# Attention query shifts written into the query strips by DMA, with double-buffered queries and one ordering stretch per set

A Trainium2 kernel in raw Bass, reviewed for correctness before it was run.

## The reference

~~~python
import numpy as np
import jax
import jax.numpy as jnp
def _softmax(x, axis=-1):
    return jax.nn.softmax(x, axis=axis)
def _gelu(x):
    return jax.nn.gelu(x, approximate=True)
def _silu(x):
    return jax.nn.silu(x)
def _sigmoid(x):
    return jax.nn.sigmoid(x)
def _layernorm(x, axis=-1, eps=1e-05):
    m = jnp.mean(x, axis=axis, keepdims=True)
    v = jnp.var(x, axis=axis, keepdims=True)
    return (x - m) / jnp.sqrt(v + eps)
def _scatter_add(tgt, idx, src, axis=0):
    return tgt.at[idx].add(src)
def _segment_sum(src, seg, n):
    return jax.ops.segment_sum(src, seg, n)
kernel_name = 'mk_macaron_d1_jaxref_r8_e9f776'
def setup_inputs(seed: int=0):
    np.random.seed(seed)
    _w = jnp.asarray
    def _L0_attn_setup():
        import jax, jax.numpy as jnp
        import numpy as np
        DILATION_RATE = 4
        SEGMENT_SIZE = 64
        key = jax.random.key(seed)
        x = jax.random.normal(key, (4, 1024, 128), dtype=jnp.float32)
        return {'x': x}
    _L0_attn_in = _L0_attn_setup()
    def _L0_ffn_setup():
        import jax, jax.numpy as jnp
        import numpy as np
        B, S, D, H, E, K, F = (1, 128, 128, 16, 8, 2, 512)
        def layernorm(x, g, b, eps=1e-05):
            m = x.mean(-1, keepdims=True)
            v = ((x - m) ** 2).mean(-1, keepdims=True)
            return (x - m) * jax.lax.rsqrt(v + eps) * g + b
        key = jax.random.key(seed)
        ks = jax.random.split(key, 8)
        n = lambda k, shape, sc: jax.random.normal(k, shape, dtype=jnp.float32) * sc
        return {'x': n(ks[0], (B, S, D), 1.0), 'w_qkv': n(ks[1], (D, 3 * D), D ** (-0.5)), 'w_o': n(ks[2], (D, D), D ** (-0.5)), 'g1': jnp.ones((D,), jnp.float32), 'b1': jnp.zeros((D,), jnp.float32), 'wg': n(ks[3], (D, E), D ** (-0.5)), 'w1': n(ks[4], (E, D, F), D ** (-0.5)), 'bb1': jnp.zeros((E, F), jnp.float32), 'w2': n(ks[5], (E, F, D), F ** (-0.5)), 'bb2': jnp.zeros((E, D), jnp.float32), 'g2': jnp.ones((D,), jnp.float32), 'b2': jnp.zeros((D,), jnp.float32)}
    _L0_ffn_in = _L0_ffn_setup()
    _d = {'L0_attn_x': _L0_attn_in['x'], 'L0_ffn_w_qkv': _L0_ffn_in['w_qkv'], 'L0_ffn_w_o': _L0_ffn_in['w_o'], 'L0_ffn_g1': _L0_ffn_in['g1'], 'L0_ffn_b1': _L0_ffn_in['b1'], 'L0_ffn_wg': _L0_ffn_in['wg'], 'L0_ffn_w1': _L0_ffn_in['w1'], 'L0_ffn_bb1': _L0_ffn_in['bb1'], 'L0_ffn_w2': _L0_ffn_in['w2'], 'L0_ffn_bb2': _L0_ffn_in['bb2'], 'L0_ffn_g2': _L0_ffn_in['g2'], 'L0_ffn_b2': _L0_ffn_in['b2']}
    _x0 = _d['L0_attn_x']
    _d['L0_attn_x'] = jax.random.normal(jax.random.fold_in(jax.random.key(seed), 1), (16, 256, 128), dtype=_x0.dtype)
    del _x0
    return _d
def reference(L0_attn_x, L0_ffn_w_qkv, L0_ffn_w_o, L0_ffn_g1, L0_ffn_b1, L0_ffn_wg, L0_ffn_w1, L0_ffn_bb1, L0_ffn_w2, L0_ffn_bb2, L0_ffn_g2, L0_ffn_b2):
    def _L0_attn_ref(x):
        import jax, jax.numpy as jnp
        import numpy as np
        DILATION_RATE = 4
        SEGMENT_SIZE = 64
        r, seg = (DILATION_RATE, SEGMENT_SIZE)
        B, S, D = x.shape
        n = S // r
        g = n // seg
        scale = 1.0 / jnp.sqrt(jnp.asarray(D, dtype=x.dtype))
        xs = x.reshape(B, g, seg, r, D)
        scores = jnp.einsum('bgqrd,bgkrd->brgqk', xs, xs) * scale
        probs = jax.nn.softmax(scores, axis=-1)
        out = jnp.einsum('brgqk,bgkrd->bgqrd', probs, xs)
        return out.reshape(B, S, D) / r
    def _L0_ffn_ref(x, w_qkv, w_o, g1, b1, wg, w1, bb1, w2, bb2, g2, b2):
        import jax, jax.numpy as jnp
        import numpy as np
        B, S, D, H, E, K, F = (1, 128, 128, 16, 8, 2, 512)
        def layernorm(x, g, b, eps=1e-05):
            m = x.mean(-1, keepdims=True)
            v = ((x - m) ** 2).mean(-1, keepdims=True)
            return (x - m) * jax.lax.rsqrt(v + eps) * g + b
        b, s, d = x.shape
        hd = d // H
        qkv = x @ w_qkv
        q, k, v = jnp.split(qkv, 3, axis=-1)
        to_heads = lambda t: t.reshape(b, s, H, hd).transpose(0, 2, 1, 3)
        q, k, v = (to_heads(q), to_heads(k), to_heads(v))
        scores = jnp.einsum('bhqd,bhkd->bhqk', q, k) / jnp.sqrt(jnp.float32(hd))
        causal = jnp.tril(jnp.ones((s, s), bool))
        scores = jnp.where(causal, scores, jnp.finfo(scores.dtype).min)
        attn = jax.nn.softmax(scores, axis=-1)
        o = jnp.einsum('bhqk,bhkd->bhqd', attn, v)
        o = o.transpose(0, 2, 1, 3).reshape(b, s, d) @ w_o
        h = layernorm(x + o, g1, b1)
        probs = jax.nn.softmax(h @ wg, axis=-1)
        topv, topi = jax.lax.top_k(probs, K)
        topv = topv / topv.sum(-1, keepdims=True)
        w = (topv[..., None] * jax.nn.one_hot(topi, E, dtype=h.dtype)).sum(-2)
        h1 = jax.nn.gelu(jnp.einsum('bsd,edf->ebsf', h, w1) + bb1[:, None, None, :])
        y = jnp.einsum('ebsf,efd->ebsd', h1, w2) + bb2[:, None, None, :]
        moe = jnp.einsum('ebsd,bse->bsd', y, w)
        return layernorm(h + moe, g2, b2)
    x = L0_attn_x
    x = x + 0.5 * _L0_ffn_ref(_layernorm(x, axis=-1), L0_ffn_w_qkv, L0_ffn_w_o, L0_ffn_g1, L0_ffn_b1, L0_ffn_wg, L0_ffn_w1, L0_ffn_bb1, L0_ffn_w2, L0_ffn_bb2, L0_ffn_g2, L0_ffn_b2)
    x = x + _L0_attn_ref(_layernorm(x, axis=-1))
    x = x + 0.5 * _L0_ffn_ref(_layernorm(x, axis=-1), L0_ffn_w_qkv, L0_ffn_w_o, L0_ffn_g1, L0_ffn_b1, L0_ffn_wg, L0_ffn_w1, L0_ffn_bb1, L0_ffn_w2, L0_ffn_bb2, L0_ffn_g2, L0_ffn_b2)
    return x
_drawn_inputs = setup_inputs
def setup_inputs(seed=0):
    import zlib
    import numpy as np
    out = dict(_drawn_inputs(seed))
    spreads = {'L0_ffn_g1': (1.0, 0.2),
     'L0_ffn_b1': (0.0, 0.1),
     'L0_ffn_bb1': (0.0, 0.303),
     'L0_ffn_bb2': (0.0, 0.1),
     'L0_ffn_g2': (1.0, 0.2),
     'L0_ffn_b2': (0.0, 0.1)}
    factors = {}
    for name, (base, spread) in spreads.items():
        noise = np.random.default_rng([zlib.crc32(name.encode()), seed]).standard_normal(out[name].shape)
        drawn = base * np.exp(spread * noise) if base else spread * noise
        out[name] = jnp.asarray(drawn.astype(out[name].dtype))
    for name, factor in factors.items():
        out[name] = (out[name] * factor).astype(out[name].dtype)
    return out
~~~

## The kernel before

This version passed the check below.

Parts that the change does not touch are left out, as marked.

~~~python
from contextlib import ExitStack
import concourse.bass as bass
from concourse import mybir
ALU = mybir.AluOpType
ACT = mybir.ActivationFunctionType
AX = mybir.AxisListType
F32 = mybir.dt.float32
BF16 = mybir.dt.bfloat16
U32 = mybir.dt.uint32
I32 = mybir.dt.int32
P = 128
SEQS, S, D = 16, 256, 128
HEADS, HD = 16, 8
E, F = 8, 512
RATE = 4
PHASE = S // RATE
CHUNKS = SEQS // 2
TOK = 2 * S
TT = TOK // P
FC = F // P
GROUPS = 4
EPS = 1e-5
MASKED = -1e30
SLOT = 32
BLOCKS = S // SLOT
JOBS = 2 * CHUNKS
SET_SIZES = (2, 2, 2, 2, 2, 2, 2, 2)
SETS = len(SET_SIZES)
FIRST_JOB = tuple(sum(SET_SIZES[:s]) for s in range(SETS + 1))
SET_OF = tuple(s for s in range(SETS) for _ in range(SET_SIZES[s]))
SET_TT = max(SET_SIZES) * TT
BATCH = 3
def set_tiles(s):
    return (2 * SET_SIZES[s] * TT * P + E * (P - 1)) // P
def set_batches(s):
    return -(-set_tiles(s) // BATCH)
FIRST_TILE = tuple(sum(set_tiles(i) for i in range(s)) for s in range(SETS + 1))
FIRST_BATCH = tuple(sum(set_batches(i) for i in range(s)) for s in range(SETS + 1))
TILES = max(set_tiles(s) for s in range(SETS))
TILE_SET = tuple(s for s in range(SETS) for _ in range(set_tiles(s)))
BATCH_SET = tuple(s for s in range(SETS) for _ in range(set_batches(s)))
RING = 4
PROBS = 3
WEIGHTS = 6
KEPT = 6
DEPTH = 3
ACTS = 4
ROW = 2 * F + FC + D
LAST_TILE = FIRST_TILE[SETS - 1]
SPARE = min(10, set_tiles(SETS - 1) - WEIGHTS)
# ... lines 51 to 54 left out
PLACES = {
    "scores0": -1.927, "scores1": -1.378, "exps0": 0.322, "exps1": 0.83, "weigh0": 1.451, "weigh1": 1.679,
    "scores2": -1.076, "scores3": -0.617, "exps2": 1.342, "exps3": 1.854, "weigh2": 2.082, "weigh3": 2.444,
    "expand": -2.689, "shift": -0.093, "rows0": 2.655, "rows1": 2.849, "norm": -4.189, "norm_apply": -3.923,
    "turn": -3.515, "project1": -3.248, "spread1": -3.541, "project0": -2.856, "spread0": -1.55, "values": -1.895,
    "bias": -1.2, "residual": 1.522, "merge": 5.196, "attn_out": 5.35, "mid_norm": 5.725, "mid_norm_apply": 6.114,
    "turn_mid": 6.856, "route": 7.124, "gate": 7.191, "rank": 11.86, "scatter0": 11.876, "scatter1": 11.917,
    "scatter2": 12.578, "scatter3": 13.235, "load_tiles0": 13.754, "load_tiles": 12.816, "load_weights0": 13.277,
    "load_weights1": 13.29, "load_weights2": 13.802, "turn_tiles0": 14.681, "turn_tiles": 14.346, "first0": 14.982,
    "first1": 15.055, "first2": 15.098, "second0": 15.141, "second1": 15.277, "second2": 15.361,
    "store_tiles": 15.433, "gather0": 22.948, "gather1": 23.074, "gather2": 23.31, "gather3": 23.765,
    "combine": 24.171, "end_norm": 24.584, "end_norm_apply": 24.789, "end_add": 24.937, "store": 27.354,
    "long_norm": 25.066, "long_norm_apply": 25.299, "long_turn": 25.391, "long_scores0": 25.706,
    "long_scores1": 25.871, "long_values0": 26.626, "long_values1": 26.909, "scatter4": 13.9, "scatter5": 14.5,
}
ENGINES = {
    "PE": ("turn", "project", "bias", "values", "scores", "exps", "weigh", "rows", "merge", "attn_out", "turn_mid",
           "route", "rank", "turn_tiles", "first", "second", "long_turn", "long_scores", "long_values"),
    "ACT": ("turn", "project", "bias", "exps", "weigh", "merge", "gate", "turn_tiles", "first", "long_turn", "long_scores"),
    "DVE": ("norm", "norm_apply", "project", "values", "expand", "scores", "shift", "rows", "attn_out",
            "mid_norm", "mid_norm_apply", "turn_mid", "route", "gate", "rank", "second", "combine", "end_norm", "end_norm_apply",
            "end_add", "long_norm", "long_norm_apply", "long_values"),
    "POOL": ("exps", "residual", "norm", "mid_norm", "mid_norm_apply", "scatter", "gather", "end_norm",
             "end_norm_apply", "long_norm"),
    "SP": ("spread", "load_tiles", "load_weights", "store_tiles", "store"),
}
BY_SEQUENCE = ("scores", "exps", "weigh", "expand", "shift", "rows")
BY_SET = ("rank", "scatter", "load_tiles", "turn_tiles", "store_tiles", "first", "second", "load_weights")
def set_of(piece):
    kind, no = piece[0], piece[1] if len(piece) > 1 else 0
    if kind in BY_SET:
        return no
    return SET_OF[no // 2 if kind in BY_SEQUENCE else no + CHUNKS if kind == "store" else no]
def turn_of(piece):
    kind, no = piece[0], piece[1] if len(piece) > 1 else 0
    if kind in BY_SET:
        return 0 if kind == "rank" else piece[2]
    if kind in BY_SEQUENCE:
        return no - 2 * FIRST_JOB[set_of(piece)]
    return (no + CHUNKS if kind == "store" else no) - FIRST_JOB[set_of(piece)]
def stretch_of(s):
    return {0: 0, 1: 1, SETS - 2: 3, SETS - 1: 4}.get(s, 2)
def make_orders():
    found = []
    def put(half, name, *piece):
        found.append((half, name, piece))
    put(0, "bias", "bias")
    for n in range(2 * JOBS):
        for j in range(GROUPS):
            for kind in ("scores", "exps", "weigh"):
                put(2 * n, f"{kind}{j}", kind, n, j)
        put(2 * n, "expand", "expand", n)
        put(2 * n, "shift", "shift", n)
        for qt in range(2):
            put(2 * n, f"rows{qt}", "rows", n, qt)
    for m in range(JOBS):
        for kind in ("norm", "norm_apply", "turn", "values", "residual", "merge", "attn_out", "mid_norm",
                     "mid_norm_apply", "turn_mid", "route", "gate"):
            put(4 * m, kind, kind, m)
        for which in range(2):
            put(4 * m, f"project{which}", "project", m, which)
            put(4 * m, f"spread{which}", "spread", m, which)
    for s in range(SETS):
        at = 4 * FIRST_JOB[s + 1] - 8
        tiles_at = max(at, tiles_at + set_batches(s - 1)) if s else at
        put(at, "rank", "rank", s)
        for t in range(SET_SIZES[s] * TT):
            put(at, f"scatter{t // 2}", "scatter", s, t)
        for q in range(set_batches(s)):
            step = tiles_at + q
            put(step, "load_tiles" if q else "load_tiles0", "load_tiles", s, q)
            put(step, "turn_tiles" if q else "turn_tiles0", "turn_tiles", s, q)
            for n, t in enumerate(batch_tiles(s, q)):
                if s == SETS - 1 and WEIGHTS <= t < WEIGHTS + SPARE:
                    put(tiles_at + 1 + 0.01 * (t - WEIGHTS + 1), "load_weights2", "load_weights", s, t)
                else:
# ... lines 131 to 156 left out
ORDER = make_orders()
IN_RING = ("turn", "project", "bias", "values", "weigh", "rows", "merge", "attn_out", "turn_mid", "route", "rank",
           "turn_tiles", "first", "second", "long_turn", "long_scores", "long_values")
RING_NO = {p: n for n, p in enumerate(p for p in ORDER["PE"] if p[0] in IN_RING)}
QUAD_NO = {p: n for n, p in enumerate(p for p in ORDER["PE"] if p[0] in ("scores", "exps"))}
EXP_NO = {p: n for n, p in enumerate(p for p in ORDER["PE"] if p[0] == "exps")}
EXP_KINDS, GELU_KINDS = ("exps", "gate", "long_scores"), ("first",)
# ... lines 164 to 167 left out
NEW_TABLE = table_changes()
def build(nc, x, w_qkv, w_o, g1, b1, wg, w1, bb1, w2, bb2, g2, b2, out):
    x_phases = x.rearrange("(c q) (n h g) d -> c g n q h d", q=2, h=2, g=2)
    out_phases = out.rearrange("(c q) (n h g) d -> c g n q h d", q=2, h=2, g=2)
    parts = nc.dram_tensor("query_key_parts", [2, 2, P, TOK], F32, kind="Internal").ap()
    packed = nc.dram_tensor("expert_weights", [E * P, ROW], F32, kind="Internal").ap()
    packed_of = packed.rearrange("(e p) n -> e p n", e=E)
    sorted_h = [nc.dram_tensor(f"sorted_rows{i}", [TILES * P, D], F32, kind="Internal").ap() for i in range(DEPTH)]
    sorted_y = [nc.dram_tensor(f"sorted_outputs{i}", [TILES * P, D], F32, kind="Internal").ap() for i in range(DEPTH)]
    with ExitStack() as ctx:
        def sb(name, shape, dt=F32):
            return ctx.enter_context(nc.sbuf_tensor(name, shape, dt))
        def sem(name):
            return ctx.enter_context(nc.semaphore(name))
        def sems(name, n):
            return [sem(f"{name}{i}") for i in range(n)]
        wqkv, wo, wgate = sb("wqkv", [P, 3 * D]), sb("wo", [P, D]), sb("wgate", [P, E])
# ... lines 185 to 188 left out
        ident, causal = sb("ident", [P, P]), sb("causal", [P, P], BF16)
        four_ident, block_mask = sb("four_ident", [P, 4, SLOT], BF16), sb("block_mask", [P, SLOT], BF16)
        head_of = sb("head_of", [P, 4])
        before_bf, ones_bf = sb("before_bf", [P, P], BF16), sb("ones_bf", [P, P], BF16)
        row_of = sb("row_of", [P, SLOT])
        expert_no, steps_of = sb("expert_no", [P, E]), sb("steps_of", [P, SET_TT])
        tile_start, tiles_before = sb("tile_start", [P, TILES]), sb("tiles_before", [P, E, E])
        zeros = sb("zeros", [P, D])
        xs = sb("xs", [P, CHUNKS * TT, D])
        xn = sb("xn", [P, 4, TT, D])
        xn_t = sb("xn_t", [P, TOK])
        qk = sb("qk", [P, 2, 2, TOK])
        q_heads = sb("q_heads", [P, 2, BLOCKS, 4, SLOT])
        q4, k4 = sb("q4", [P, GROUPS, TOK]), sb("k4", [P, 2, GROUPS, TOK])
        q4s = sb("q4s", [P, 2, GROUPS, S])
        values = sb("values", [P, 2, TT, HEADS, SLOT])
        probs = sb("probs", [P, PROBS, 4, 3 * P])
        shift_cols, shift_rows = sb("shift_cols", [P, BLOCKS, SLOT]), sb("shift_rows", [P, S])
        attn_t = sb("attn_t", [P, 2, GROUPS, S])
        denom = sb("denom", [P, 2, HEADS])
        attn, attn_feat = sb("attn", [P, TT, D]), sb("attn_feat", [P, TOK])
        stats, moments = sb("stats", [P, 4, TT, 6]), sb("moments", [P, 4, TT, 2])
        var_eps, rstd, power = sb("var_eps", [P, 4, TT]), sb("rstd", [P, 4, TT]), sb("power", [P, TT])
        h_rows = sb("h_rows", [P, KEPT, TT, D])
        h_t = attn_feat
        logits = sb("logits", [P, TT, E])
        top8, top8_at = sb("top8", [P, TT, 8]), sb("top8_at", [P, TT, 8], U32)
# ... lines 216 to 232 left out
        long_xn = sb("long_xn", [P, TT, 132])
        long_xn_t = sb("long_xn_t", [P, TOK])
        long_e = sb("long_e", [P, 2, 2, P])
        long_rec = sb("long_rec", [P, TT])
        one_in, one_out = sb("one_in", [P, 1]), sb("one_out", [P, 1])
        ps_quad = ctx.enter_context(nc.psum_tensor("ps_quad", [P, 4, 512], F32))
        ps_ring = ctx.enter_context(nc.psum_tensor("ps_ring", [P, RING, 512], F32))
        w_in, small_in, x_in = sem("w_in"), sem("small_in"), sems("x_in", CHUNKS)
        const_dve, const_pool = sem("const_dve"), sem("const_pool")
        bias_ready, halved, packed_in = sem("bias_ready"), sem("halved"), sem("packed_in")
        values_cleared = sem("values_cleared")
        zeroed = sem("zeroed")
        ring_full, ring_free = sem("ring_full"), sems("ring_free", RING)
        pair_full, pair_free = sems("pair_full", 2), sems("pair_free", 2)
        dve_done = sem("dve_done")
        xn_ready, mid_ready, h_scaled, h_ready = sem("xn_ready"), sem("mid_ready"), sem("h_scaled"), sem("h_ready")
        parts_out = sems("parts_out", 2)
        parts_in = [sems("queries_in", 2), sems("keys_in", 2)]
        expanded, shift_ready, selected = sem("expanded"), sem("shift_ready"), sem("selected")
        gap_ready, gap_exp_ready = sem("gap_ready"), sem("gap_exp_ready")
        chosen_ready, places_ready = sem("chosen_ready"), sem("places_ready")
        scattered, tiles_in, weights_in = sems("scattered", DEPTH), sems("tiles_in", 2), sems("weights_in", WEIGHTS)
        spare_in = sems("spare_in", SPARE)
        tile_y_ready, tile_y_out = sem("tile_y_ready"), sems("tile_y_out", 2)
        gathered, combined = sems("gathered", 2), sem("combined")
        last_rows_in, last_result = sems("last_rows_in", TT), sem("last_result")
        var_ready, rstd_ready = sems("var_ready", 4), sems("rstd_ready", 4)
        residual_ready, end_normed, end_scaled = sem("residual_ready"), sem("end_normed"), sem("end_scaled")
        result_ready, stored, table_set = sem("result_ready"), sem("stored"), sem("table_set")
# ... lines 262 to 272 left out
        def freed(eng, piece):
            eng.wait_ge(free_sem(piece), RING_NO[piece] // RING + 1)
        def pair_used(eng, piece, a):
            eng.wait_ge(pair_full[a], QUAD_NO[piece] + 1)
        def pair_emptied(eng, piece, a):
            eng.wait_ge(pair_free[a], QUAD_NO[piece] + 1)
        NORM, MID, END, LONG = range(4)
        def chunk_rows(m):
            return xs[:, TT * (m % CHUNKS):TT * (m % CHUNKS) + TT, :]
        unused = ([k4[:, :, :, :].rearrange("p a j t -> p (a j t)")[:, ROW * i:ROW * i + ROW] for i in range(3)]
                  + [values[:, :, :, :, :].rearrange("p a t h d -> p (a t h d)")[:, ROW * i:ROW * i + ROW]
                     for i in range(3)]
                  + [probs[:, :, :, :].rearrange("p a i n -> p (a i n)")[:, ROW * i:ROW * i + ROW] for i in range(3)]
                  + [q4[:, :, :].rearrange("p j t -> p (j t)")[:, 0:ROW]])
        def spare_no(k):
            return k - LAST_TILE - WEIGHTS if 0 <= k - LAST_TILE - WEIGHTS < SPARE else None
        def ring_no(k):
            return k if k < LAST_TILE + WEIGHTS else k - SPARE
        def slot_user(k):
            if spare_no(k) is not None or k < WEIGHTS:
                return None
            before = ring_no(k) - WEIGHTS
            return before if before < LAST_TILE + WEIGHTS else before + SPARE
        def weights_of(k):
            return weights[:, ring_no(k) % WEIGHTS, :] if spare_no(k) is None else unused[spare_no(k)]
        def weights_landed(k):
            if spare_no(k) is None:
# ... lines 300 to 307 left out
        def batch_of(n):
            return BATCH_SET[n], n - FIRST_BATCH[BATCH_SET[n]]
        def batches_stored(s, par):
            return 16 * ((FIRST_BATCH[s + 1] + 1 - par) // 2)
        def rows_scattered(s):
            return sum(2 * 16 * TT * SET_SIZES[i] for i in range(s % DEPTH, s + 1, DEPTH))
        SMALL = 7
        PACKED = 3 + E
        CONSTANTS_POOL = 4
        CONSTANTS_DVE = 4
        block = ctx.enter_context(nc.Block())
        @block.sync
        def _(sp):
# ... lines 321 to 337 left out
            def pack():
                sp.dma_start(packed_of[:, :, 0:F], w1).then_inc(packed_in, 16)
                for e in range(E):
                    sp.dma_start(packed_of[e, :, F:2 * F].rearrange("p (c n) -> p c n", c=FC),
                                 w2[e].rearrange("(c p) n -> p c n", p=P)).then_inc(packed_in, 16)
                sp.dma_start(packed_of[:, :, 2 * F + FC:ROW], bb2.unsqueeze(1).broadcast_to([E, P, D])
                             ).then_inc(packed_in, 16)
                sp.wait_ge(bias_ready, 1)
                sp.dma_start(packed_of[:, :, 2 * F:2 * F + FC].rearrange("e p c -> p e c"),
                             bb1_t[:, :].rearrange("p (e c) -> p e c", e=E)).then_inc(packed_in, 16)
                sp.wait_ge(const_pool, CONSTANTS_POOL)
                for i in range(DEPTH):
                    sp.dma_start(sorted_h[i].rearrange("(t p) d -> p t d", p=P),
                                 zeros[:, :].unsqueeze(1).broadcast_to([P, TILES, D])).then_inc(zeroed, 16)
            def spread(m, which):
                rows = parts[m % 2, which]
                into = k4[:, m % 2, :, :] if which else q4
                freed(sp, ("project", m, which))
                sp.dma_start(rows, qk[:, m % 2, which, :]).then_inc(parts_out[which], 16)
                if m and not which:
                    sp.wait_ge(shift_ready, 2 * m)
                elif m >= 2:
                    pair_used(sp, ("exps", 2 * m - 3, GROUPS - 1), 1)
                elif m == 0 and which:
                    sp.wait_ge(const_dve, CONSTANTS_DVE)
                    sp.wait_ge(const_pool, CONSTANTS_POOL)
                sp.wait_ge(parts_out[which], 16 * (m + 1))
                of_head = rows.rearrange("(j i d) t -> i d j t", j=GROUPS, i=4)
                for i in range(4):
                    sp.dma_start(into[32 * i + 4:32 * i + 4 + HD, :, :], of_head[i]
                                 ).then_inc(parts_in[which][m % 2], 16)
            def load_tiles(s, q):
                if q == 0:
                    sp.wait_ge(scattered[s % DEPTH], rows_scattered(s))
                n = batch_no(s, q)
                if n >= 2:
                    freed(sp, ("turn_tiles",) + batch_of(n - 2))
                k = len(batch_tiles(s, q))
                sp.dma_start(tile_rows[:, n % 2, 0:k, :],
                             sorted_h[s % DEPTH][BATCH * q * P:(BATCH * q + k) * P, :].rearrange("(t p) d -> p t d", p=P)
                             ).then_inc(tiles_in[n % 2], 16)
            def load_weights(s, t):
                k = tile_no(s, t)
                if t == 0:
# ... lines 382 to 386 left out
                before = slot_user(k)
                if before is not None:
                    freed(sp, ("second",) + tile_of(before))
                row = sp.value_load(expert_at[0:1, s % DEPTH, t:t + 1], min_val=0, max_val=(E - 1) * P)
                landed, count = weights_landed(k)
                sp.dma_start(weights_of(k), packed[bass.ds(row, P), :]).then_inc(landed, 16)
            def store_tiles(s, q):
                n = batch_no(s, q)
                sp.wait_ge(tile_y_ready, n + 1)
# ... lines 396 to 398 left out
            def store_sequence(c, q):
                for g in range(2):
                    sp.dma_start(out_phases[c, g][:, q, :, :],
                                 chunk_rows(c)[PHASE * g:PHASE * g + PHASE, 2 * q:2 * q + 2, :]).then_inc(stored, 16)
            def store(c):
                if CHUNKS + c == JOBS - 1:
                    for h in range(2):
                        sp.wait_ge(last_result, h + 1)
                        store_sequence(c, h)
                    return
                sp.wait_ge(result_ready, CHUNKS + c + 1)
                for q in range(2):
                    store_sequence(c, q)
            pieces = {"spread": spread, "load_tiles": load_tiles, "load_weights": load_weights,
                      "store_tiles": store_tiles, "store": store}
            for kind, *at in ORDER["SP"]:
                if kind in pieces:
                    pieces[kind](*at)
                if (kind, *at) == ("spread", 0, 0):
                    load_rows()
                if (kind, *at) == ("spread", 1, 0):
                    pack()
            sp.wait_ge(stored, 64 * CHUNKS)
        @block.tensor
        def _(pe):
# ... lines 424 to 437 left out
            def project_values(m):
# ... lines 439 to 443 left out
                mm.then_inc(ring_full, 1)
            def scores(n, i):
                m, at = n // 2, n % 2 * S
                if i == 0:
# ... lines 448 to 455 left out
                for a in range(2):
# ... lines 457 to 464 left out
                    for j in (2 * a, 2 * a + 1):
                        rows = slice(32 * j, 32 * j + SLOT)
                        pe.matmul(ps_quad[:, j, split:9 * SLOT],
                                  q_heads[rows, n % 2, soon, :, :].rearrange("p h q -> p (h q)"),
                                  qk[rows, m % 2, 1, at:at + SLOT * (soon + 1)],
                                  start=False, stop=True, tile_position=(32 * j, 0), skip_group_check=True)
                for a in range(2):
                    for j in (2 * a, 2 * a + 1):
                        rows = slice(32 * j, 32 * j + SLOT)
                        diagonal = ps_quad[:, j, SLOT * late:9 * SLOT].rearrange("p (b k) -> p b k", k=SLOT)
                        mm = pe.matmul(diagonal[:, ::soon + 1, :],
                                       four_ident[rows, :, :].rearrange("p h q -> p (h q)"),
                                       block_mask[rows, :].unsqueeze(1).broadcast_to([SLOT, 2, SLOT]),
                                       start=False, stop=True, tile_position=(32 * j, 0), skip_group_check=True)
                    mm.then_inc(pair_full[a], 1)
            def exps(n, j):
                at, par = n % 2 * S, n // 2 % 2
                if j == 0:
                    pe.wait_ge(shift_ready, n + 1)
                    pe.wait_ge(parts_in[1][par], 64 * (n // 4 + 1))
                for a in range(2):
                    pe.wait_ge(pair_free[a], QUAD_NO["exps", n, j])
                    for i in (2 * a, 2 * a + 1):
                        rows = slice(32 * i, 32 * i + SLOT)
                        pe.matmul(ps_quad[:, i, 0:P], k4[rows, par, j, at + P:at + S], q4s[rows, n % 2, j, P:S],
                                  start=True, stop=True, tile_position=(32 * i, 0))
                    for i in (2 * a, 2 * a + 1):
                        rows = slice(32 * i, 32 * i + SLOT)
                        mm = pe.matmul(ps_quad[:, i, P:3 * P], k4[rows, par, j, at:at + P], q4s[rows, n % 2, j, :],
                                       start=True, stop=True, tile_position=(32 * i, 0))
                    mm.then_inc(pair_full[a], 1)
            def weigh(n, j):
                use, par, b = ("weigh", n, j), n // 2 % 2, n % 2
                r = EXP_NO["exps", n, j] % PROBS
                if j == 0 and b == 0:
                    freed(pe, ("values", n // 2))
                pe.wait_ge(selected, 2 * EXP_NO["exps", n, j] + 2)
                take(pe, use)
                for i in range(4):
                    to = bank(use)[32 * i:32 * i + SLOT, 0:S]
                    pe.matmul(to, values[:, par, 2 * b, 4 * j + i, :], probs[:, r, i, P:3 * P],
                              start=True, stop=False, tile_position=(0, 32 * i))
                for i in range(4):
                    to = bank(use)[32 * i:32 * i + SLOT, P:S]
                    mm = pe.matmul(to, values[:, par, 2 * b + 1, 4 * j + i, :], probs[:, r, i, 0:P],
                                   start=False, stop=True, tile_position=(0, 32 * i))
                mm.then_inc(ring_full, 1)
# ... lines 512 to 630 left out
        def _(sc):
# ... lines 632 to 638 left out
            def project(m, which):
                if which:
# ... lines 641 to 644 left out
                    sc.activation(qk[:, m % 2, which, :], bank(("project", m, which)), ACT.Copy
                                  ).then_inc(free_sem(("project", m, which)), 1)
            def exps(n, j):
                r = EXP_NO["exps", n, j]
                if r >= PROBS:
                    before = r - PROBS
                    full(sc, ("weigh", before // GROUPS, before % GROUPS))
                for a in range(2):
                    pair_used(sc, ("exps", n, j), a)
                    sc.activation(probs[:, r % PROBS, 2 * a:2 * a + 2, :], ps_quad[:, 2 * a:2 * a + 2, 0:3 * P], ACT.Exp,
                                  scale=HD ** -0.5).then_inc(pair_free[a], 1)
            def weigh(n, j):
                use = ("weigh", n, j)
                if n >= 2 and j == 0:
# ... lines 659 to 729 left out
        def _(dve):
            count = [0]
            def step(ins):
                count[0] += 1
                ins.then_inc(dve_done, 1)
            def settle():
                dve.wait_ge(dve_done, count[0])
            def statistics(which, rows_of):
# ... lines 738 to 772 left out
            def project_values(m):
# ... lines 774 to 779 left out
                dve.tensor_copy(values[:, m % 2, :, :, 0:HD],
                                bank(use).rearrange("p (t h d) -> p t h d", t=TT, h=HEADS)).then_inc(free_sem(use), 1)
            def expand(n):
                m, at = n // 2, n % 2 * S
                if n == 0:
                    dve.wait_ge(const_dve, 3)
                freed(dve, ("project", m, 0))
                if n >= 2:
                    pair_used(dve, ("scores", n - 2, GROUPS - 1), 1)
                for h in range(4):
                    ins = dve.tensor_scalar(q_heads[:, n % 2, :, h, :],
                                            qk[:, m % 2, 0, at:at + S].rearrange("p (b q) -> p b q", b=BLOCKS),
                                            head_of[:, h:h + 1], None, ALU.mult)
                ins.then_inc(expanded, 1)
            def scores(n, i):
                late, soon = BLOCKS - 1 - i, i
                split = SLOT * (late + 1)
                for a in range(2):
                    groups = slice(2 * a, 2 * a + 2)
                    pair_used(dve, ("scores", n, i), a)
                    dve.tensor_reduce(shift_cols[:, late, groups], ps_quad[:, groups, 0:split], AX.X, ALU.max)
                    dve.tensor_reduce(shift_cols[:, soon, groups], ps_quad[:, groups, split:9 * SLOT], AX.X, ALU.max
                                      ).then_inc(pair_free[a], 1)
            def shift(n):
                par = n // 2 % 2
                for a in range(2):
                    pair_emptied(dve, ("scores", n, GROUPS - 1), a)
                step(dve.transpose(shift_rows[:, :], shift_cols[:, :, :].rearrange("p b r -> p (b r)")))
                dve.wait_ge(parts_in[0][par], 64 * (n // 4 + 1))
                if n >= 2:
                    pair_used(dve, ("exps", n - 2, GROUPS - 1), 1)
                settle()
                dve.tensor_tensor(q4s[:, n % 2, :, :], q4[:, :, n % 2 * S:n % 2 * S + S],
                                  shift_rows[:, :].unsqueeze(1).broadcast_to([P, GROUPS, S]), ALU.add
                                  ).then_inc(shift_ready, 1)
            def rows(n, qt):
                use, tt = ("rows", n, qt), 2 * (n % 2) + qt
                if n >= 2 and n % 2 == 0 and qt == 0:
                    full(dve, ("merge", n // 2 - 1))
                full(dve, use)
                heads = bank(use).rearrange("p (h c) -> p h c", h=HEADS)
                step(dve.reciprocal(denom[:, qt, :], heads[:, :, HD]))
                settle()
                dve.tensor_tensor(attn[:, tt, :].rearrange("p (h d) -> p h d", h=HEADS), heads[:, :, 0:HD],
                                  denom[:, qt, :].unsqueeze(2).broadcast_to([P, HEADS, HD]), ALU.mult
                                  ).then_inc(free_sem(use), 1)
            def attn_out(m):
                use = ("attn_out", m)
                full(dve, use)
                dve.tensor_tensor(xn[:, m % 4, :, :], bank(use).rearrange("p (t d) -> p t d", t=TT),
                                  xn[:, m % 4, :, :], ALU.add).then_inc(free_sem(use), 1)
            def mid_norm(m):
                freed(dve, ("attn_out", m))
# ... lines 833 to 858 left out
            def gate(m):
# ... lines 860 to 870 left out
                dve.tensor_tensor(chosen_bf[:, s % 2, first:first + TT, :], chosen[:, s % 2, 0, first:first + TT, :],
                                  chosen[:, s % 2, 1, first:first + TT, :], ALU.add).then_inc(chosen_ready, 1)
                dve.wait_ge(gap_exp_ready, m + 1)
                step(dve.tensor_scalar(gate_den[:, :], gap_exp[:, :], 1.0, None, ALU.add))
# ... lines 875 to 911 left out
            def second(s, t):
# ... lines 913 to 916 left out
                dve.tensor_tensor(tile_y[:, n % 2, t % BATCH, :], bank(use)[:, 0:D],
                                  weights_of(k)[:, 2 * F + FC:ROW], ALU.add).then_inc(free_sem(use), 1)
                if t == batch_tiles(s, t // BATCH)[-1]:
                    freed(dve, use)
# ... lines 921 to 1020 left out
            def long_values(c, b):
# ... lines 1022 to 1024 left out
                pair = bank(use).rearrange("p (q n) -> p q n", q=2)
                step(dve.reciprocal(long_rec[:, 2 * b:2 * b + 2], pair[:, :, D]))
                settle()
                for qt in range(2):
                    tt = 2 * b + qt
                    ins = dve.scalar_tensor_tensor(out=rows[:, tt, :], in0=pair[:, qt, 0:D],
                                                   scalar=long_rec[:, tt:tt + 1], in1=rows[:, tt, :],
                                                   op0=ALU.mult, op1=ALU.add)
                ins.then_inc(free_sem(use), 1)
            dve.memset(q4[:, :, :], 0.0)
            dve.memset(shift_cols[:, :, :], 0.0).then_inc(const_dve, 1)
            def constants():
                dve.wait_ge(const_pool, CONSTANTS_POOL)
                dve.tensor_reduce(row_of[:, :], ident[:, :].rearrange("p (a r) -> p r a", r=SLOT), AX.X, ALU.add
                                  ).then_inc(const_dve, 1)
                for j in range(GROUPS):
                    at = slice(SLOT * j, SLOT * j + SLOT)
                    dve.tensor_copy(block_mask[at, :], causal[at, at])
                dve.wait_ge(const_dve, 2)
                dve.tensor_copy(four_ident[:, :, :], row_of[:, :].unsqueeze(1).broadcast_to([P, 4, SLOT]))
                dve.tensor_reduce(head_of[:, :], row_of[:, :].rearrange("p (h d) -> p h d", d=HD), AX.X, ALU.add
                                  ).then_inc(const_dve, 1)
            def strips():
                for par in range(2):
                    for j in range(GROUPS):
                        dve.tensor_scalar(k4[:, par, j, :], row_of[:, j:j + 1].broadcast_to([P, TOK]), -1.0, None,
                                          ALU.mult)
                dve.memset(long_xn[:, :, D:D + 1], float(RATE))
                dve.memset(long_e[:, :, :, :], 0.0)
                dve.memset(chosen_bf[:, :, SET_TT, :], 0.0).then_inc(const_dve, 1)
            pieces = {"norm": norm, "norm_apply": norm_apply, "project": project, "values": project_values,
                      "expand": expand, "scores": scores, "shift": shift, "rows": rows, "attn_out": attn_out, "mid_norm": mid_norm,
                      "mid_norm_apply": mid_norm_apply, "turn_mid": turn_mid, "route": route,
                      "gate": gate, "rank": rank, "second": second, "combine": combine, "end_norm": end_norm,
                      "end_norm_apply": end_norm_apply, "end_add": end_add, "long_norm": long_norm,
                      "long_norm_apply": long_norm_apply, "long_values": long_values}
            for kind, *at in ORDER["DVE"]:
                if kind in pieces:
                    pieces[kind](*at)
                if (kind, *at) == ("norm", 0):
                    constants()
# ... lines 1066 to 1068 left out
        def _(pool):
            def exps(n, j):
                r = EXP_NO["exps", n, j]
                for a in range(2):
# ... lines 1073 to 1088 left out
            def residual(m):
# ... lines 1090 to 1092 left out
                pool.tensor_tensor(chunk_rows(m), chunk_rows(m), b2_half[:, :].unsqueeze(1).broadcast_to([P, TT, D]),
                                   ALU.add).then_inc(residual_ready, 1)
            def mid_norm_apply(m):
                if m >= KEPT:
# ... lines 1097 to 1100 left out
                pool.tensor_tensor(xn[:, m % 4, :, :], xn[:, m % 4, :, :],
                                   g1_row[:, :].unsqueeze(1).broadcast_to([P, TT, D]), ALU.mult).then_inc(h_scaled, 1)
                pool.wait_ge(h_scaled, m + 1)
                pool.tensor_tensor(h_rows[:, m % KEPT, :, :], xn[:, m % 4, :, :],
                                   b1_row[:, :].unsqueeze(1).broadcast_to([P, TT, D]), ALU.add).then_inc(h_ready, 1)
            def scatter(s, t):
                if t == 0:
# ... lines 1108 to 1110 left out
                if s >= DEPTH and t == 0:
                    for par in range(2):
                        pool.wait_ge(tile_y_out[par], batches_stored(s - DEPTH, par))
                m, slot = FIRST_JOB[s] + t // TT, first_slot(s) + t
                for n in range(2):
# ... lines 1116 to 1119 left out
            def gather(m, tt):
                s = SET_OF[m]
                slot = first_slot(s) + (m - FIRST_JOB[s]) * TT + tt
                if tt == 0:
                    for par in range(2):
                        pool.wait_ge(tile_y_out[par], batches_stored(s, par))
                    if m >= 2:
                        pool.wait_ge(result_ready, m - 1)
# ... lines 1128 to 1176 left out
_INS = ['L0_attn_x', 'L0_ffn_w_qkv', 'L0_ffn_w_o', 'L0_ffn_g1', 'L0_ffn_b1', 'L0_ffn_wg', 'L0_ffn_w1',
        'L0_ffn_bb1', 'L0_ffn_w2', 'L0_ffn_bb2', 'L0_ffn_g2', 'L0_ffn_b2']
def kernel(**inputs):
# ... lines 1180 to 1185 left out
    for name in _INS:
        a = _np.ascontiguousarray(inputs[name])
        arrays[f"in_{name}"] = a
        args.append(nc.dram_tensor(f"in_{name}", a.shape, _mybir.dt.from_np(a.dtype), kind="ExternalInput").ap())
    out = nc.dram_tensor("out_rows", [SEQS, S, D], _mybir.dt.float32, kind="ExternalOutput").ap()
# ... lines 1191 to 1194 left out
~~~

## The change

The running score maximum used to be added to the queries on the vector engine: `q4s = q4 + shift_rows`, a full-width pass for every sequence. The new version spreads the queries directly into a double-buffered `q4s` and zeroes its unused rows once. A new SP piece, `lift`, copies only the four shift rows of each 32-partition slot into place by DMA, broadcast over the groups. Vector work per sequence shrinks to one transpose, and `stretch_of` becomes a table with one entry per set.

~~~diff
--- before.py
+++ after.py
@@ -24,8 +24,9 @@
 SLOT = 32
 BLOCKS = S // SLOT
 JOBS = 2 * CHUNKS
 SET_SIZES = (2, 2, 2, 2, 2, 2, 2, 2)
+STRETCHES = (0, 1, 2, 3, 4, 5, 6, 7)
 SETS = len(SET_SIZES)
 FIRST_JOB = tuple(sum(SET_SIZES[:s]) for s in range(SETS + 1))
 SET_OF = tuple(s for s in range(SETS) for _ in range(SET_SIZES[s]))
 SET_TT = max(SET_SIZES) * TT
@@ -65,8 +66,9 @@
     "store_tiles": 15.433, "gather0": 22.948, "gather1": 23.074, "gather2": 23.31, "gather3": 23.765,
     "combine": 24.171, "end_norm": 24.584, "end_norm_apply": 24.789, "end_add": 24.937, "store": 27.354,
     "long_norm": 25.066, "long_norm_apply": 25.299, "long_turn": 25.391, "long_scores0": 25.706,
     "long_scores1": 25.871, "long_values0": 26.626, "long_values1": 26.909, "scatter4": 13.9, "scatter5": 14.5,
+    "lift": -0.043,
 }
 ENGINES = {
     "PE": ("turn", "project", "bias", "values", "scores", "exps", "weigh", "rows", "merge", "attn_out", "turn_mid",
            "route", "rank", "turn_tiles", "first", "second", "long_turn", "long_scores", "long_values"),
@@ -75,11 +77,11 @@
             "mid_norm", "mid_norm_apply", "turn_mid", "route", "gate", "rank", "second", "combine", "end_norm", "end_norm_apply",
             "end_add", "long_norm", "long_norm_apply", "long_values"),
     "POOL": ("exps", "residual", "norm", "mid_norm", "mid_norm_apply", "scatter", "gather", "end_norm",
              "end_norm_apply", "long_norm"),
-    "SP": ("spread", "load_tiles", "load_weights", "store_tiles", "store"),
+    "SP": ("spread", "lift", "load_tiles", "load_weights", "store_tiles", "store"),
 }
-BY_SEQUENCE = ("scores", "exps", "weigh", "expand", "shift", "rows")
+BY_SEQUENCE = ("scores", "exps", "weigh", "expand", "shift", "rows", "lift")
 BY_SET = ("rank", "scatter", "load_tiles", "turn_tiles", "store_tiles", "first", "second", "load_weights")
 def set_of(piece):
     kind, no = piece[0], piece[1] if len(piece) > 1 else 0
     if kind in BY_SET:
@@ -92,9 +94,9 @@
     if kind in BY_SEQUENCE:
         return no - 2 * FIRST_JOB[set_of(piece)]
     return (no + CHUNKS if kind == "store" else no) - FIRST_JOB[set_of(piece)]
 def stretch_of(s):
-    return {0: 0, 1: 1, SETS - 2: 3, SETS - 1: 4}.get(s, 2)
+    return STRETCHES[s]
 def make_orders():
     found = []
     def put(half, name, *piece):
         found.append((half, name, piece))
@@ -104,8 +106,9 @@
             for kind in ("scores", "exps", "weigh"):
                 put(2 * n, f"{kind}{j}", kind, n, j)
         put(2 * n, "expand", "expand", n)
         put(2 * n, "shift", "shift", n)
+        put(2 * n, "lift", "lift", n)
         for qt in range(2):
             put(2 * n, f"rows{qt}", "rows", n, qt)
     for m in range(JOBS):
         for kind in ("norm", "norm_apply", "turn", "values", "residual", "merge", "attn_out", "mid_norm",
@@ -198,13 +201,12 @@
         xn = sb("xn", [P, 4, TT, D])
         xn_t = sb("xn_t", [P, TOK])
         qk = sb("qk", [P, 2, 2, TOK])
         q_heads = sb("q_heads", [P, 2, BLOCKS, 4, SLOT])
-        q4, k4 = sb("q4", [P, GROUPS, TOK]), sb("k4", [P, 2, GROUPS, TOK])
-        q4s = sb("q4s", [P, 2, GROUPS, S])
+        q4s, k4 = sb("q4s", [P, 2, GROUPS, TOK]), sb("k4", [P, 2, GROUPS, TOK])
         values = sb("values", [P, 2, TT, HEADS, SLOT])
         probs = sb("probs", [P, PROBS, 4, 3 * P])
-        shift_cols, shift_rows = sb("shift_cols", [P, BLOCKS, SLOT]), sb("shift_rows", [P, S])
+        shift_cols, shift_rows = sb("shift_cols", [P, BLOCKS, SLOT]), sb("shift_rows", [P, 2, S])
         attn_t = sb("attn_t", [P, 2, GROUPS, S])
         denom = sb("denom", [P, 2, HEADS])
         attn, attn_feat = sb("attn", [P, TT, D]), sb("attn_feat", [P, TOK])
         stats, moments = sb("stats", [P, 4, TT, 6]), sb("moments", [P, 4, TT, 2])
@@ -248,8 +250,9 @@
         xn_ready, mid_ready, h_scaled, h_ready = sem("xn_ready"), sem("mid_ready"), sem("h_scaled"), sem("h_ready")
         parts_out = sems("parts_out", 2)
         parts_in = [sems("queries_in", 2), sems("keys_in", 2)]
         expanded, shift_ready, selected = sem("expanded"), sem("shift_ready"), sem("selected")
+        shift_in = sems("shift_in", 2)
         gap_ready, gap_exp_ready = sem("gap_ready"), sem("gap_exp_ready")
         chosen_ready, places_ready = sem("chosen_ready"), sem("places_ready")
         scattered, tiles_in, weights_in = sems("scattered", DEPTH), sems("tiles_in", 2), sems("weights_in", WEIGHTS)
         spare_in = sems("spare_in", SPARE)
@@ -282,9 +285,9 @@
         unused = ([k4[:, :, :, :].rearrange("p a j t -> p (a j t)")[:, ROW * i:ROW * i + ROW] for i in range(3)]
                   + [values[:, :, :, :, :].rearrange("p a t h d -> p (a t h d)")[:, ROW * i:ROW * i + ROW]
                      for i in range(3)]
                   + [probs[:, :, :, :].rearrange("p a i n -> p (a i n)")[:, ROW * i:ROW * i + ROW] for i in range(3)]
-                  + [q4[:, :, :].rearrange("p j t -> p (j t)")[:, 0:ROW]])
+                  + [q4s[:, 0, :, :].rearrange("p j t -> p (j t)")[:, 0:ROW]])
         def spare_no(k):
             return k - LAST_TILE - WEIGHTS if 0 <= k - LAST_TILE - WEIGHTS < SPARE else None
         def ring_no(k):
             return k if k < LAST_TILE + WEIGHTS else k - SPARE
@@ -350,14 +353,12 @@
                     sp.dma_start(sorted_h[i].rearrange("(t p) d -> p t d", p=P),
                                  zeros[:, :].unsqueeze(1).broadcast_to([P, TILES, D])).then_inc(zeroed, 16)
             def spread(m, which):
                 rows = parts[m % 2, which]
-                into = k4[:, m % 2, :, :] if which else q4
+                into = k4[:, m % 2, :, :] if which else q4s[:, m % 2, :, :]
                 freed(sp, ("project", m, which))
                 sp.dma_start(rows, qk[:, m % 2, which, :]).then_inc(parts_out[which], 16)
-                if m and not which:
-                    sp.wait_ge(shift_ready, 2 * m)
-                elif m >= 2:
+                if m >= 2:
                     pair_used(sp, ("exps", 2 * m - 3, GROUPS - 1), 1)
                 elif m == 0 and which:
                     sp.wait_ge(const_dve, CONSTANTS_DVE)
                     sp.wait_ge(const_pool, CONSTANTS_POOL)
@@ -365,8 +366,17 @@
                 of_head = rows.rearrange("(j i d) t -> i d j t", j=GROUPS, i=4)
                 for i in range(4):
                     sp.dma_start(into[32 * i + 4:32 * i + 4 + HD, :, :], of_head[i]
                                  ).then_inc(parts_in[which][m % 2], 16)
+            def lift(n):
+                sp.wait_ge(shift_ready, n + 1)
+                if n >= 4:
+                    pair_used(sp, ("exps", n - 4, GROUPS - 1), 1)
+                for i in range(4):
+                    at = slice(32 * i, 32 * i + 4)
+                    sp.dma_start(q4s[at, n // 2 % 2, :, n % 2 * S:n % 2 * S + S],
+                                 shift_rows[at, n % 2, :].unsqueeze(1).broadcast_to([4, GROUPS, S])
+                                 ).then_inc(shift_in[n % 2], 16)
             def load_tiles(s, q):
                 if q == 0:
                     sp.wait_ge(scattered[s % DEPTH], rows_scattered(s))
                 n = batch_no(s, q)
@@ -408,9 +418,9 @@
                     return
                 sp.wait_ge(result_ready, CHUNKS + c + 1)
                 for q in range(2):
                     store_sequence(c, q)
-            pieces = {"spread": spread, "load_tiles": load_tiles, "load_weights": load_weights,
+            pieces = {"spread": spread, "lift": lift, "load_tiles": load_tiles, "load_weights": load_weights,
                       "store_tiles": store_tiles, "store": store}
             for kind, *at in ORDER["SP"]:
                 if kind in pieces:
                     pieces[kind](*at)
@@ -479,19 +489,20 @@
                     mm.then_inc(pair_full[a], 1)
             def exps(n, j):
                 at, par = n % 2 * S, n // 2 % 2
                 if j == 0:
-                    pe.wait_ge(shift_ready, n + 1)
+                    pe.wait_ge(shift_in[n % 2], 64 * (n // 2 + 1))
+                    pe.wait_ge(parts_in[0][par], 64 * (n // 4 + 1))
                     pe.wait_ge(parts_in[1][par], 64 * (n // 4 + 1))
                 for a in range(2):
                     pe.wait_ge(pair_free[a], QUAD_NO["exps", n, j])
                     for i in (2 * a, 2 * a + 1):
                         rows = slice(32 * i, 32 * i + SLOT)
-                        pe.matmul(ps_quad[:, i, 0:P], k4[rows, par, j, at + P:at + S], q4s[rows, n % 2, j, P:S],
+                        pe.matmul(ps_quad[:, i, 0:P], k4[rows, par, j, at + P:at + S], q4s[rows, par, j, at + P:at + S],
                                   start=True, stop=True, tile_position=(32 * i, 0))
                     for i in (2 * a, 2 * a + 1):
                         rows = slice(32 * i, 32 * i + SLOT)
-                        mm = pe.matmul(ps_quad[:, i, P:3 * P], k4[rows, par, j, at:at + P], q4s[rows, n % 2, j, :],
+                        mm = pe.matmul(ps_quad[:, i, P:3 * P], k4[rows, par, j, at:at + P], q4s[rows, par, j, at:at + S],
                                        start=True, stop=True, tile_position=(32 * i, 0))
                     mm.then_inc(pair_full[a], 1)
             def weigh(n, j):
                 use, par, b = ("weigh", n, j), n // 2 % 2, n % 2
@@ -800,19 +811,14 @@
                     dve.tensor_reduce(shift_cols[:, late, groups], ps_quad[:, groups, 0:split], AX.X, ALU.max)
                     dve.tensor_reduce(shift_cols[:, soon, groups], ps_quad[:, groups, split:9 * SLOT], AX.X, ALU.max
                                       ).then_inc(pair_free[a], 1)
             def shift(n):
-                par = n // 2 % 2
                 for a in range(2):
                     pair_emptied(dve, ("scores", n, GROUPS - 1), a)
-                step(dve.transpose(shift_rows[:, :], shift_cols[:, :, :].rearrange("p b r -> p (b r)")))
-                dve.wait_ge(parts_in[0][par], 64 * (n // 4 + 1))
                 if n >= 2:
-                    pair_used(dve, ("exps", n - 2, GROUPS - 1), 1)
-                settle()
-                dve.tensor_tensor(q4s[:, n % 2, :, :], q4[:, :, n % 2 * S:n % 2 * S + S],
-                                  shift_rows[:, :].unsqueeze(1).broadcast_to([P, GROUPS, S]), ALU.add
-                                  ).then_inc(shift_ready, 1)
+                    dve.wait_ge(shift_in[n % 2], 64 * (n // 2))
+                dve.transpose(shift_rows[:, n % 2, :], shift_cols[:, :, :].rearrange("p b r -> p (b r)")
+                              ).then_inc(shift_ready, 1)
             def rows(n, qt):
                 use, tt = ("rows", n, qt), 2 * (n % 2) + qt
                 if n >= 2 and n % 2 == 0 and qt == 0:
                     full(dve, ("merge", n // 2 - 1))
@@ -1030,9 +1036,9 @@
                     ins = dve.scalar_tensor_tensor(out=rows[:, tt, :], in0=pair[:, qt, 0:D],
                                                    scalar=long_rec[:, tt:tt + 1], in1=rows[:, tt, :],
                                                    op0=ALU.mult, op1=ALU.add)
                 ins.then_inc(free_sem(use), 1)
-            dve.memset(q4[:, :, :], 0.0)
+            dve.memset(q4s[:, 0, :, :], 0.0)
             dve.memset(shift_cols[:, :, :], 0.0).then_inc(const_dve, 1)
             def constants():
                 dve.wait_ge(const_pool, CONSTANTS_POOL)
                 dve.tensor_reduce(row_of[:, :], ident[:, :].rearrange("p (a r) -> p r a", r=SLOT), AX.X, ALU.add
@@ -1044,8 +1050,9 @@
                 dve.tensor_copy(four_ident[:, :, :], row_of[:, :].unsqueeze(1).broadcast_to([P, 4, SLOT]))
                 dve.tensor_reduce(head_of[:, :], row_of[:, :].rearrange("p (h d) -> p h d", d=HD), AX.X, ALU.add
                                   ).then_inc(const_dve, 1)
             def strips():
+                dve.memset(q4s[:, 1, :, :], 0.0)
                 for par in range(2):
                     for j in range(GROUPS):
                         dve.tensor_scalar(k4[:, par, j, :], row_of[:, j:j + 1].broadcast_to([P, TOK]), -1.0, None,
                                           ALU.mult)
~~~

## The check

The check is the build for the chip, then a run in the instruction-level simulator with its race detector on. The run must end, and the outputs must be finite and agree with the reference within bounds. The ways it can end:

A. it passes
B. a data race: two accesses to the same memory (SBUF, PSUM or DRAM) that nothing orders, a PSUM bank conflict among them
C. a semaphore race: a wait that different increments can meet, or an increment or clear that is not ordered with a wait and can change what the wait sees
D. deadlock or hang: instructions wait on each other for ever, whether the build finds the cycle, the simulator stops, or the run times out
E. NaN or inf turns up in an output or on the way
F. wrong values: finite, but they differ from the reference by more than the check allows
G. a read of memory that was never written or still holds another tile's data, or an access out of bounds
H. the build refuses the kernel: no space, an operand or instruction that the hardware rules do not allow, or a check of the builder such as low-precision accumulation
I. the chip stops the program with an error

## The review, before the run

**Layout of `q4s`.** `spread` writes partitions 32i+4 to 32i+11 and `lift` writes 32i to 32i+3. The remaining rows come from two memsets, `q4s[:, 0]` at the start and `q4s[:, 1]` in `strips()`. `k4` carries -1 only at row j of each slot for group j. The transpose puts head 4j+i at partition 32i+j, so the matmul subtracts the same shift as before. The other broadcast rows meet zeros in `k4`. Numerics are unchanged.

**Memsets against DMA writes.** SP runs `spread(0, 1)` (-3.541) before `spread(0, 0)` and `lift(0)`. There it waits `const_dve` for 4, which the last instruction of `strips()` completes. Every later SP write to either half follows both memsets. PE inherits this through the DMA semaphores, as it already did for `k4`.

**Reuse of `q4s`.** `spread(m, 0)` overwrites job m-2, read last by `exps(2m-3, 3)`; it waits `pair_used(sp, ("exps", 2 * m - 3, GROUPS - 1), 1)`. `lift(n)` overwrites the half used by n-4 and waits for `exps(n-4, 3)`. PE is in order, so pair 1 covers pair 0.

**`shift_rows`.** `lift(n)` waits `shift_ready >= n + 1`. `shift(n)` waits `shift_in[n % 2] >= 64 * (n // 2)`, which is all of `lift(n-2)`: 64 for n=2 and n=3, 128 for n=4. Each lift has four DMAs of 16.

**Semaphore counts.** PE waits `shift_in` for `64 * (n // 2 + 1)`. `lift(n+2)` cannot start until `shift(n+2)` has seen that same total, so increments of two lifts never mix. `parts_in[0]` moves to PE with count `64 * (n // 4 + 1)`. `spread(m+2, 0)` follows `exps(2m+1, 3)`, so its increments are ordered too.

**DRAM `parts`.** The write in `spread(m, 0)` precedes its `pair_used` wait, so the old `shift_ready` ordering needs a replacement. `freed(sp, ("project", m, 0))` supplies it. PE issues `project(m, 0)` at 4m-2.856, after `exps(2m-3, 0)` at 4m-5.678, which waited for job m-2's `parts_in[0]`. The same chain covers reuse of `qk`.

**Deadlock.** The order is shift -0.093, lift -0.043, exps0 0.322. `exps(2m-2, 0)` at 4m-3.678 lies before `project(m, 1)` on PE, and SP blocks for that projection in `spread(m, 1)` at 4m-3.541. The needed `lift(2m-2)` sits at 4m-4.043, earlier on SP. Store, tile and weight pieces depend on smaller positions.

**Spare weights.** The last slot is now `q4s[:, 0]`, 2048 elements against `ROW` 1156. Its last reader is `exps(29, 3)`. The spare loads already take over `k4`, whose last reader is `exps(31, 3)`. The wait is in left-out lines, but any wait valid for `k4` covers this.

**Space.** `q4` plus old `q4s` equals the new `q4s`. `shift_rows` grows by 1 KiB per partition, and two semaphores are added. SBUF is fairly full, so this is a small risk.

**Least trusted: `shift_cols`.** The old `settle()` after the transpose is gone. DVE goes from `transpose(n)`, which reads `shift_cols`, to `scores(n+1, 0)` at 2n+0.073, which writes it. PE's `scores(n+1, 0)` does not wait for the shift, so only DVE program order separates the two. This is a write after a read on one in-order engine. The earlier instruction's input streams first, unlike the read-after-write that the Trainium skill's VectorE page warns about. A detector demanding a semaphore here would report a race.

**Second doubt.** `stretch_of` now returns 0 to 7, and no printed line uses it. The visible `PLACES` has no key by stretch, but an unseen table could reorder the later sets.

A 70%, B 14%, C 2%, D 4%, E 1%, F 2%, G 2%, H 4%, I 1%

Forecast: A

## The result

The version failed with a data race.

~~~text
RaceCondition: Single-core race (core 0)
WRITE(shift_cols) without proper synchronization with prior op READ(shift_cols) which is DVE instruction #70, but this WRITE is only synchronized with DVE instructions through #68.
Prior Instruction I-15035 : DVE StreamTranspose wait:S[pair_free1]>=4 out=[dt.float32@shift_rows_set:[[512, 128], [1, 256]]] in=[dt.float32@shift_cols_set:[[256, 128], [1, 256]]]  update:S[shift_ready]++1
Current Instruction I-15037 : DVE TensorReduce wait:S[pair_full0]>=5 out=[dt.float32@shift_cols_set+224:[[256, 128], [1, 2]]] in=[dt.float32@ps_quad_set:[[2048, 128], [512, 2], [1, 256]]] op=AluOpType.max axis=AxisListType.X 
~~~

## The repair

A later version passed the same check. Against the failing version:

~~~diff
--- before.py
+++ after.py
@@ -799,18 +799,20 @@
                     pair_used(dve, ("scores", n - 2, GROUPS - 1), 1)
                 for h in range(4):
                     ins = dve.tensor_scalar(q_heads[:, n % 2, :, h, :],
                                             qk[:, m % 2, 0, at:at + S].rearrange("p (b q) -> p b q", b=BLOCKS),
                                             head_of[:, h:h + 1], None, ALU.mult)
                 ins.then_inc(expanded, 1)
             def scores(n, i):
                 late, soon = BLOCKS - 1 - i, i
                 split = SLOT * (late + 1)
+                if n and i == 0:
+                    dve.wait_ge(shift_ready, n)
                 for a in range(2):
                     groups = slice(2 * a, 2 * a + 2)
                     pair_used(dve, ("scores", n, i), a)
                     dve.tensor_reduce(shift_cols[:, late, groups], ps_quad[:, groups, 0:split], AX.X, ALU.max)
                     dve.tensor_reduce(shift_cols[:, soon, groups], ps_quad[:, groups, split:9 * SLOT], AX.X, ALU.max
                                       ).then_inc(pair_free[a], 1)
             def shift(n):
                 for a in range(2):
                     pair_emptied(dve, ("scores", n, GROUPS - 1), a)
~~~

## Why

**The fault.** `shift(n)` reads all of `shift_cols` with a transpose, and `scores(n+1, 0)` overwrites part of it with `tensor_reduce`. Both run on DVE. Before the change the transpose was wrapped in `step(...)`, which raises `dve_done`. `settle()` then made DVE wait for `count[0]` increments before the add into `q4s`. That wait was needed so the add could read `shift_rows`. It also put the transpose's read of `shift_cols` before every later DVE instruction.

The change moves the consumer of `shift_rows` to SP, so both `step` and `settle()` leave `shift`. The transpose now raises only `shift_ready`, and the one printed wait on it is in `lift`, on SP. DVE itself no longer waits for the transpose before reusing `shift_cols`.

**How the message comes about.** The prior instruction waits `pair_free1` for 4. In `shift`, `pair_emptied` waits for `QUAD_NO["scores", n, 3] + 1`, so the scores piece has number 3. PE's quad pieces begin with the four scores pieces of sequence 0, which gives n = 0.

The current instruction waits `pair_full0` for 5, so its piece has number 4. It writes at `shift_cols_set+224`, which is 32 × 7, so `late` is 7 and i is 0. It takes two groups of 256 columns, and `split` is 32 × 8 = 256. It is therefore the first reduce of `scores(1, 0)` with a = 0, which writes columns 224 and 225.

The wait on `pair_full0` does not help. By the `PLACES` values, `scores(1, 0)` stands at 2 − 1.927 = 0.073 and `exps(0, 0)` at 0.322. PE can issue the matmuls of `scores(1, 0)` before it reaches any wait that depends on the transpose of sequence 0. The tool says the same: the read is DVE instruction #70, and the write is synchronized only through #68. Which instruction #68 is cannot be counted out, because parts of the DVE stream are left out.

**The repair.** At the top of `scores` it adds:

`if n and i == 0:`
`    dve.wait_ge(shift_ready, n)`

`shift_ready` rises by one per transpose, so the value n means that transposes 0 to n−1 have completed. For n = 1 DVE waits for the transpose of `shift(0)` before the reported write. The test `i == 0` is enough, because DVE issues the later scores pieces of that sequence after this wait. By the positions, `shift(n-1)` at 2n − 2.093 precedes `scores(n, 0)` at 2n − 1.927, so DVE does not wait for something it has yet to issue.

The wait is on the reader's completion semaphore, so it is a real ordering and not a way to hide the access from the detector. The repair contains nothing else, and the version with it passed. The lift, the double-buffered `q4s`, the moved `parts_in[0]` wait and the new `STRETCHES` table therefore needed no correction for this check.

**Not settled.** The failing run stopped at the first race, so it does not show how many later sequences would also have raced. A wait of DVE for `shift_ready` at n + 1 directly after the transpose in `shift` should order the pair too, at the price of an earlier stall (not run).

## On a chip

The evidence does not settle this, but harm looks unlikely: the Trainium skill's page "VectorE: DVE Perf Modes" describes a pipeline flush after every operation, though it adds that a next operation that is not held starts earlier, and its measured stale cases between instructions are reads after writes, not a write after a read. By the code, the reduce must also consume 256 PSUM columns before each result, while the transpose has only 256 columns to read, so probably only the checker objects. Nothing shown ran this version on a chip.

## The review in hindsight

The review found the exact place and mechanism but chose another letter. Under "Least trusted: `shift_cols`" it said the old `settle()` was gone, that PE's next scores do not wait for the shift, and that "only DVE program order separates the two". It even wrote that a detector "demanding a semaphore here would report a race", then gave B 14% and forecast A.

The step that went wrong is "This is a write after a read on one in-order engine. The earlier instruction's input streams first". That is an argument about the chip's pipeline. The check also runs a race detector, and the review, without support, put most of its weight on the detector accepting program order for this kind of pair.

The code pointed the other way. In `shift`, `pair_emptied` makes DVE wait on `pair_free`, which the scores reduces on DVE itself raise. In the printed code `step` and `settle` serve to make DVE wait for DVE. The author's working version thus treated program order as insufficient, at least for a read after a write, and the removed `settle()` was the only visible line that ordered this read before the next write. Once no replacement was found, B should have led.

## What to carry to other kernels

When a change removes a same-engine wait because its consumer moved to another engine, list every buffer that wait protected, including the inputs of the instruction it waited for. A wait placed for a read after a write may also order a write after a read on a different tensor. With the race detector on, in-order issue on one engine did not count as ordering here, so check that a semaphore wait, direct or through a chain, or an explicit drain orders each reuse of an input after its reader's completion.
